# A change to a kernel

A Trainium2 kernel in raw Bass. Each change is traced through the code before it is run; then its result is given, and at the end why.

## The inputs

From the reference program:

~~~python
kernel_name = 'mk_adj_preln_d4_adj_r2_98d958'
~~~

The reference program's inputs, by name, type and shape:

~~~text
x: float32 [5120, 64]
adj: float32 [5120, 5120]
L0_gnn_W_u: float32 [64, 64]
L0_gnn_diag_u: float32 [2048]
L0_gnn_par_u: float32 [2]
L0_gnn_W_i: float32 [64, 64]
L0_gnn_diag_i: float32 [3072]
L0_gnn_par_i: float32 [2]
L0_gnn_ln_gamma: float32 [64]
L0_gnn_ln_beta: float32 [64]
L2_gnn_weights: float32 [4, 64, 64]
L2_gnn_bias: float32 [64]
L3_gnn_W: float32 [64, 64]
L3_gnn_b: float32 [64]
~~~

## The kernel

This version passes the check below. Parts that the changes do not touch are left out, as marked.

~~~python
import concourse.bass as bass
from concourse import mybir
from contextlib import ExitStack
import numpy as np
F32 = mybir.dt.float32
ALU = mybir.AluOpType
ACT = mybir.ActivationFunctionType
AX = mybir.AxisListType
P = 128
N = 5120
D = 64
U = 2048
B = 512
SUB = B // P
NB = N // B
NT = N // P
ROWS = NB // 2
CH = 2 * SUB
PAIR = 2 * B
COLS = NT // 2
PER_ROW = CH // 2
CHUNKS = 6
GW = CHUNKS * P
NG = -(-N // GW)
CHUNKS_LAST = NT - (NG - 1) * CHUNKS
TURN_BANKS = 4
TURN_EARLY = {3: (0, 6), 5: (1, 6), 8: (2, 2)}
BEGUN = 2
SUMS_WITHIN = {5: 0, 7: 1, 10: 2}
SUMS_AHEAD = 4
X_PARTS = [(0, 2), (2, 5), (5, 10)]
PASSES = 5
MOVED_BANK = 3
VECTOR_FROM, VECTOR_LAST = 2, 0
VECTOR_CHUNKS = 1
EARLY_SLOTS = 1
LATE_SLOTS = 4
SLOTS = EARLY_SLOTS + NB + LATE_SLOTS
KEPT = CHUNKS_LAST // 2
ONCE = SLOTS + KEPT
AT_START = [0] + list(range(EARLY_SLOTS + NB, SLOTS)) + [ONCE] + list(range(EARLY_SLOTS + NB - KEPT, EARLY_SLOTS + NB))
OPEN_BANKS = 5
EPS = 1e-5
SQ = 32
STAGE_WORDS = CHUNKS * PAIR
TILE_WORDS = 2 * PAIR
class Chain:
    def __init__(self, eng, sem):
        self.eng, self.sem, self.n = eng, sem, 0
    def step(self, ins):
        ins.then_inc(self.sem, 1)
        self.n += 1
        self.eng.wait_ge(self.sem, self.n)
LAG = [7, 7, 7, 12]
NORM, MAKE = 3, 4
WEIGH = {0: 7, 3: 5}
READY = [11, 4, 4, 8, None]
WEIGHED = (0, 3)
KEPT_FROM = 12
EARLY_FROM, EARLY_EVERY, EARLY_ROWS = 2, 2, 2
def kept_slot(m, j):
    return SLOTS + j if m == 0 else EARLY_SLOTS + (m - 1) * KEPT + j
class Plan:
# ... lines 64 to 66 left out
        self.rows = []
# ... lines 68 to 156 left out
        self.part_no = {row: i for i, row in enumerate(self.part_rows)}
# ... lines 158 to 161 left out
        self.bank, self.bank_before = {}, {}
# ... lines 163 to 194 left out
        for after in range(left - 1, 0, -1):
# ... lines 196 to 203 left out
    def used_no(self, n):
        return self.dual_no[n] if n in self.dual_no else self.own_no[n]
    def row_at(self, step, delay, *passes):
        r = self.ended.get(step - delay)
        return [] if r is None or self.rows[r][0] not in passes else [r]
def gnn_stack(nc, x_d, adj_d, wu_d, du_d, pu_d, wi_d, di_d, pi_d, gam_d, bet_d, w2_d, b2_d, w3_d, b3_d, out_d):
    plan = Plan()
    ctx = ExitStack()
    with ctx:
        def sb(name, shape, dt=F32, stack=ctx):
            return stack.enter_context(nc.sbuf_tensor(name, shape, dt))
        def sem(name):
            return ctx.enter_context(nc.semaphore(name))
        adj_t = nc.dram_tensor("adj_t", (ROWS, P, NT * PAIR), F32, kind="Internal").ap()
        staged = sb("staged", [P, 2 * STAGE_WORDS])
        X = sb("X", [P, NT, D])
        E = sb("E", [P, NT, D])
        t_cur = sb("t_cur", [P, CHUNKS, D])
        t_t = sb("t_t", [P, GW // 2])
        deg_part = sb("deg_part", [P, NT, NG])
        dis = sb("dis", [P, NT])
        diag = sb("diag", [P, NT])
        par = sb("par", [P, 4])
# ... lines 227 to 239 left out
        room = staged[:, 2 * STAGE_WORDS - 4 * B:2 * STAGE_WORDS].rearrange("p (i a d) -> p i a d", i=4, d=D)
        cen = [room[:, i] for i in range(2)]
        sq = [room[:, 2 + i] for i in range(2)]
        with ExitStack() as early:
# ... lines 244 to 248 left out
        R0 = h_flat[:, :].rearrange("p (t d) -> p t d", d=D)
        ego_t = [cen[0][:, i * SUB:(i + 1) * SUB, :].rearrange("p a d -> p (a d)") for i in range(2)]
        S = [cen[1][:, i * SUB:(i + 1) * SUB, :] for i in range(2)]
        diag_rows = t_t[0:NT, 0:P]
        over_last = [sb(f"over_last{j}", [P, TILE_WORDS]) for j in range(NB)]
        over_wide = [sb(f"over_wide{j}", [P, TILE_WORDS]) for j in range(EARLY_SLOTS)]
        R = sb("R", [P, NT, D])
        C12 = sb("C12", [P, 2, NT, D])
        feat_t = sb("feat_t", [P, B])
        part = sb("part", [P, ROWS, B])
        over_staged = [staged[:, j * TILE_WORDS:(j + 1) * TILE_WORDS] for j in range(LATE_SLOTS)]
        y_sb = [staged[:, LATE_SLOTS * TILE_WORDS + i * B:LATE_SLOTS * TILE_WORDS + (i + 1) * B] for i in range(2)]
        c12_flat = C12[:, :, :, :].rearrange("p w t d -> p (w t d)")
        over_c12 = [c12_flat[:, j * TILE_WORDS:(j + 1) * TILE_WORDS] for j in range(KEPT)]
        over_y = staged[:, LATE_SLOTS * TILE_WORDS:(LATE_SLOTS + 1) * TILE_WORDS]
        whole = [w[:, :] for w in over_wide + over_last] + over_staged + over_c12 + [over_y]
        out_rows = sq
        C1, C2 = C12[:, 0], C12[:, 1]
        turned = [ctx.enter_context(nc.psum_tensor(f"turned{i}", [P, B], F32)) for i in range(TURN_BANKS)]
        acc = [ctx.enter_context(nc.psum_tensor(f"acc{i}", [P, B], F32)) for i in range(2)]
        t_acc = ctx.enter_context(nc.psum_tensor("t_acc", [P, B], F32))
        t_rows = ctx.enter_context(nc.psum_tensor("t_rows", [P, B], F32))
        aux = [t_acc, t_rows]
        aux_rows = [a[:, :].rearrange("p (a d) -> p a d", d=D) for a in aux]
        open_bank = [acc[1][:, :], acc[0][:, :]] + [turned[i][:, :] for i in range(OPEN_BANKS - 2)]
        weigh_bank = [turned[TURN_BANKS - 1], t_rows]
        feat_bank = t_rows
        weighed = turned[TURN_BANKS - 1][:, :].rearrange("p (a d) -> p a d", d=D)
        y_rows_bank = t_acc
        z_at = (LATE_SLOTS * TILE_WORDS + 2 * B, LATE_SLOTS * TILE_WORDS + 3 * B)
        z_sb = [staged[:, z:z + B] for z in z_at]
        raw_in = [sem(f"raw_in{s}") for s in range(NB)]
        whole_in = [sem(f"whole_in{s}") for s in range(len(whole))]
        stored = [sem(f"stored{s}") for s in range(2)]
        kept_stored = [sem(f"kept_stored{j}") for j in range(2)]
        early_in = sem("early_in")
        late_in = sem("late_in")
        weights_ready = sem("weights_ready")
        x_in = [sem(f"x_in{i}") for i in range(len(X_PARTS))]
        diag_in = sem("diag_in")
        diag_turned = sem("diag_turned")
        diag_ready = sem("diag_ready")
        made = sem("made")
        chunk_turned = sem("chunk_turned")
        chunk_copied = sem("chunk_copied")
# ... lines 294 to 314 left out
        multiplied = sem("multiplied")
        part_saved = sem("part_saved")
        y_saved = sem("y_saved")
        y_rows = sem("y_rows")
        y_squares = sem("y_squares")
        y_read = sem("y_read")
        rows_ready = sem("rows_ready")
        source_ready = sem("source_ready")
        feat_turned = sem("feat_turned")
        feat_copied = sem("feat_copied")
        feat_mult = sem("feat_mult")
        mult_read = sem("mult_read")
        weigh_saved = sem("weigh_saved")
        x_ready = sem("x_ready")
        deg_ready = sem("deg_ready")
        dis_ready = sem("dis_ready")
        out_ready = sem("out_ready")
        out_stored = [sem(f"out_stored{i}") for i in range(2)]
        dve_step = sem("dve_step")
        pool_step = sem("pool_step")
        adj_v = adj_d.rearrange("(m a p) k -> p m a k", a=SUB, p=P)
        x_v = x_d.rearrange("(t p) d -> p t d", p=P)
        out_v = out_d.rearrange("(m a p) d -> p m a d", a=CH, p=P)
        FEATURES = [R, E, C2, C1, R]
        UNITS = 2 * ROWS
        END_V = 2 * ROWS + 4
        LN_START = [("start", m) for m in range(NB)]
        LN_H = []
        for m in range(ROWS + 1):
            LN_H += [("h", m)] * (m < ROWS) + [("x", m - 1)] * (m >= 1)
        LN_PASS = [(p, m) for p, m in plan.rows if p in WEIGHED]
        LN_NO = {x: i for i, x in enumerate(LN_START + LN_H + LN_PASS)}
        CENTRED_NO = {x: i for i, x in enumerate([x for x in LN_START + LN_H + LN_PASS if x[0] != "h"])}
        Y_READ_NO = {}
        for r, (p, m) in enumerate(plan.rows):
            if p != 2:
                Y_READ_NO[r] = len(Y_READ_NO) + 1
        BY_TENSOR = [r for r, (p, m) in enumerate(plan.rows) if p == 3 or r + 1 == len(plan.rows)]
        BY_VECTOR = [r for r in range(len(plan.rows)) if r not in BY_TENSOR]
        def y_node(r):
            rows = y_rows_bank[:, :] if r in BY_TENSOR else z_sb[r % 2]
            return rows.rearrange("p (a d) -> p a d", d=D)
        def features_no(p, m):
            return m + 1 if p == 0 else ROWS + plan.row_no[p - 1, m] + 1
        def mult_no(r, batch=0):
            q = plan.weigh_no[r]
            return 2 * q + batch + 1 if q < ROWS else ROWS + q + 1
        def read_no(r, batch=0, half=0):
            q = plan.weigh_no[r]
            return 4 * q + 2 * batch + half + 1 if q < ROWS else 3 * ROWS + q + 1
        def wait_loaded(eng, n):
            if n in plan.load_no:
                eng.wait_ge(whole_in[plan.slot[n]], 16 * plan.load_no[n])
        def chunks(g):
            return CHUNKS_LAST if g == NG - 1 else CHUNKS
        def chunk_no(g, u, i):
            return g * (UNITS * CHUNKS) + u * chunks(g) + i
        def unit_no(g, u):
            return g * UNITS + u
        def raw_of(g, m):
            return raw_last[:, m] if g == NG - 1 else raw[:, m]
        def pair_no(g, m):
            return g * ROWS + m
        def staged_pair(g, m):
            i = pair_no(g, m) % 2
            return staged[:, i * STAGE_WORDS:(i + 1) * STAGE_WORDS]
        def turned_into(g, u):
            if g == NG - 1:
                return whole[kept_slot(u // 2, u % 2)]
            half = STAGE_WORDS // 2
            return staged_pair(g, u // 2)[:, u % 2 * half:(u % 2 + 1) * half]
        def stored_by(g, u):
            if g == NG - 1:
                return kept_stored[u % 2], 16 * (u // 2 + 1)
            p = pair_no(g, u // 2)
            return stored[p % 2], 16 * (p // 2 + 1)
        def by_vector(g, m):
            return m < VECTOR_LAST if g == NG - 1 else pair_no(g, m) >= VECTOR_FROM
        def banks(g, m):
            return range(2 * chunks(g) - 2 * VECTOR_CHUNKS * by_vector(g, m))
        def is_moved(g, m, j):
            return j == MOVED_BANK and 0 < pair_no(g, m) < (NG - 1) * ROWS and not by_vector(g, m)
        PAIRS = [(g, m) for g in range(NG) for m in range(ROWS)]
        TURNS = [(g, m, j) for g, m in PAIRS for j in banks(g, m)]
        TURN_NO = {x: n for n, x in enumerate(TURNS)}
        MOVED_NO = {x: n + 1 for n, x in enumerate(x for x in TURNS if is_moved(*x))}
        COPIED_NO = {x: n + 1 for n, x in enumerate(x for x in TURNS if not is_moved(*x))}
        VECTOR_NO = {x: n + 1 for n, x in enumerate(x for x in PAIRS if by_vector(*x))}
        def last_turn(g, m, u):
            return [j for j in banks(g, m) if u == 1 or j < chunks(g)][-1]
        def wait_turned(eng, g, m):
            eng.wait_ge(chunk_turned, TURN_NO[g, m, banks(g, m)[-1]] + 1)
            if by_vector(g, m):
                eng.wait_ge(vector_turned, VECTOR_NO[g, m])
        def wait_copied(eng, g, m, u=1):
            eng.wait_ge(chunk_copied, COPIED_NO[g, m, last_turn(g, m, u)])
            if (g, m, MOVED_BANK) in MOVED_NO:
                eng.wait_ge(bank_moved, MOVED_NO[g, m, MOVED_BANK])
            if u == 1 and by_vector(g, m):
                eng.wait_ge(vector_turned, VECTOR_NO[g, m])
        def wait_stage_free(eng, g, m):
            p = pair_no(g, m) - 2
            if g < NG - 1 and p >= 0:
                eng.wait_ge(stored[p % 2], 16 * (p // 2 + 1))
                eng.wait_ge(used, 2 * p + 2)
        def sums_of(g, i):
            ahead = [(0, SUMS_AHEAD + 2 * i + j) for j in range(2)] if g == 0 else []
            behind = [(g + 1, 2 * i - 2 + j) for j in range(2)] if i >= 1 else [(g, NB - 2 + j) for j in range(2)]
            return [x for x in ahead if x[1] < NB] + [x for x in behind if 0 < x[0] < NG]
        PAIR_SUMS = [x for g in range(NG) for i in range(ROWS) for x in sums_of(g, i)]
        ACT_SUMS = [x for x in PAIR_SUMS if 0 < x[0] < NG - 1 or x[0] == NG - 1 and x[1] % 2 == 1 and x[1] < NB - 2]
        SUMS = [(0, m) for m in range(SUMS_AHEAD)] + [x for x in PAIR_SUMS if x not in ACT_SUMS]
        SUM_NO = {x: i + 1 for i, x in enumerate(SUMS)}
        ACT_SUM_NO = {x: SUB * (i + 1) for i, x in enumerate(ACT_SUMS)}
        def wait_summed(eng, g, m):
            if (g, m) in SUM_NO:
                eng.wait_ge(deg_summed, SUM_NO[g, m])
            else:
                eng.wait_ge(act_summed, ACT_SUM_NO[g, m])
        def of(m):
            return slice(m * SUB, (m + 1) * SUB)
        def of_pair(m):
            return slice(m * CH, (m + 1) * CH)
        def over_features(v, n=CH):
            return v.unsqueeze(2).broadcast_to([P, n, D])
        def over_nodes(v, n=CH):
            return v[:, :].unsqueeze(1).broadcast_to([P, n, D])
        def every_other(v, batch, odd):
            return v[:, batch * SUB:(batch + 1) * SUB, :].rearrange("p (i e) d -> p i e d", e=2)[:, :, odd, :]
        def weigh_view(odd):
            return weigh_bank[odd][:, :].rearrange("p (i w d) -> p i w d", i=2, w=4)
        ego_turning = [acc[0][:, 0:SUB * D], t_rows[:, 0:SUB * D]]
        ego_product = acc[1][:, 0:SUB * D].rearrange("p (a d) -> p a d", d=D)
        N_STEPS = plan.steps
        TOTAL_UNITS = NG * UNITS
# ... lines 450 to 452 left out
            def load_x(i):
                t = slice(X_PARTS[i][0] * SUB, X_PARTS[i][1] * SUB)
                sp.dma_start(X[:, t, :], x_v[:, t, :]).then_inc(x_in[i], 16)
            def load_first(m):
                sp.dma_start(raw[:, m], adj_v[:, m, :, 0:GW]).then_inc(raw_in[m], 16)
# ... lines 458 to 465 left out
            def store(g, m):
                wait_copied(sp, g, m)
                at = g * CHUNKS * PAIR
                sp.dma_start(adj_t[m, :, at:at + STAGE_WORDS], staged_pair(g, m)).then_inc(stored_by(g, 2 * m)[0], 16)
            def store_kept(u):
                wait_copied(sp, NG - 1, u // 2, u % 2)
                at = (NG - 1) * CHUNKS * PAIR + u % 2 * TILE_WORDS
                sp.dma_start(adj_t[u // 2, :, at:at + TILE_WORDS], turned_into(NG - 1, u)).then_inc(stored_by(NG - 1, u)[0], 16)
            def load_next(g, m):
                wait_turned(sp, g, m // 2)
                wait_summed(sp, g, m)
                src = adj_v[:, m, :, (g + 1) * GW:(g + 1) * GW + chunks(g + 1) * P]
                sp.dma_start(raw_of(g + 1, m), src).then_inc(raw_in[m], 16)
            def load_turned(n):
                p, m, k, dual = plan.tiles[n]
                j = plan.slot[n]
                sp.dma_start(whole[j], adj_t[m, :, k * TILE_WORDS:(k + 1) * TILE_WORDS]).then_inc(whole_in[j], 16)
            def first_load(n):
                p, m, k, dual = plan.tiles[n]
                g = (2 * k + 1) // CHUNKS
                for u in (2 * m, 2 * m + 1):
                    sp.wait_ge(*stored_by(g, u))
                load_turned(n)
# ... lines 489 to 524 left out
        def _(pe):
            def multiply(v, t, tile, count, bank, start, stop):
                for c in range(count):
                    for h in range(2):
                        last = nc.tensor.matmul(bank[h * D:(h + 1) * D, :], v[:, t + c, :],
                                                tile[:, (2 * c + h) * B:(2 * c + h + 1) * B],
                                                start=start and c == 0, stop=stop and c == count - 1)
                return last
            def products_for_t(g, m):
                pe.wait_ge(raw_in[m], g * 16 + 16)
                columns = chunks(g) * P // 2
                for a in range(SUB):
                    for h in range(2):
                        last = nc.tensor.matmul(t_acc[h * D:(h + 1) * D, 0:columns], E[:, m * SUB + a, :],
                                                raw_of(g, m)[:, a, h * columns:(h + 1) * columns],
                                                start=(m == 0 and a == 0), stop=(m == NB - 1 and a == SUB - 1))
                if m == NB - 1:
                    last.then_inc(t_done, 1)
            def wait_bank(x):
                if x in MOVED_NO:
                    pe.wait_ge(bank_moved, MOVED_NO[x])
                else:
                    pe.wait_ge(chunk_copied, COPIED_NO[x])
            def turn_banks(g, m, some):
                for j in some:
                    n = TURN_NO[g, m, j]
                    if n >= TURN_BANKS:
                        wait_bank(TURNS[n - TURN_BANKS])
                    c, h = divmod(j, 2)
                    for a in range(SUB):
                        b, sub = divmod(2 * a + h, SUB)
                        last = nc.tensor.transpose(turned[n % TURN_BANKS][:, a * P:(a + 1) * P],
                                                   raw_of(g, 2 * m + b)[:, sub, c * P:(c + 1) * P], ident[:, :])
                    last.then_inc(chunk_turned, 1)
            def turn_unit(g, u, some):
                turn_banks(g, u // 2, [u % 2 * chunks(g) + i for i in some if u % 2 * chunks(g) + i in banks(g, u // 2)])
            pe.wait_ge(made, 3)
            pe.wait_ge(diag_in, 16 * 2)
            nc.tensor.transpose(t_rows[:, 0:NT], diag_rows, ident[0:NT, 0:NT]).then_inc(diag_turned, 1)
            for m in range(NB + 2):
                if m < NB:
# ... lines 566 to 570 left out
                    for i in range(2):
                        last = nc.tensor.transpose(ego_turning[m % 2][:, i * P:(i + 1) * P],
                                                   S[m % 2][:, 2 * i:2 * i + 2, :].rearrange("p a d -> p (a d)"), ident[:, :])
                    last.then_inc(ego_turned, 1)
                if 1 <= m <= NB:
                    r = m - 1
# ... lines 577 to 581 left out
                    for i in range(2):
                        last = nc.tensor.matmul(ego_product[:, 2 * i:2 * i + 2, :], ego_t[r % 2][:, i * P:(i + 1) * P],
                                                w_in[:, 0 if r * B < U else 1, :], start=True, stop=True)
                    last.then_inc(ego_mult, 1)
                if m >= 2:
                    pe.wait_ge(e_ready, m - 1)
# ... lines 588 to 590 left out
            def turn_t(g):
                pe.wait_ge(t_copied, g + 1)
                for b in range(chunks(g) // 2):
                    last = nc.tensor.transpose(t_rows[:, b * P:(b + 1) * P], t_t[:, b * P:(b + 1) * P], ident[:, :])
                last.then_inc(t_turned, 1)
            def rows_of_h(m):
                pe.wait_ge(h_added, (NG - 1) * ROWS + m + 1)
                if m >= 2:
                    pe.wait_ge(squared, LN_NO["h", m - 2] + 1)
                for a in range(SUB):
                    last = nc.tensor.matmul(aux[m % 2][:, a * P:(a + 1) * P], h_acc[:, m, a * P:(a + 1) * P],
                                            centring[:, :], start=True, stop=True)
                last.then_inc(h_rows, 1)
            def product_for_h(g, u):
                pair = pair_no(g, u // 2)
                if u % 2 == 0 and pair >= 2:
                    pe.wait_ge(h_added, pair - 1)
                multiply(t_cur, u % 2 * (chunks(g) // 2), turned_into(g, u), chunks(g) // 2, acc[pair % 2],
                         u % 2 == 0, u % 2 == 1).then_inc(used, 1)
# ... lines 610 to 643 left out
            def open_wait(group):
                before = plan.bank_before[group]
                if before and before[0] == "own":
                    pe.wait_ge(y_saved, plan.row_no[before[1:]] + 1)
                elif before:
                    pe.wait_ge(part_saved, plan.part_no[before[1:]] + 1)
            for s in range(N_STEPS):
                if s == 1:
# ... lines 652 to 654 left out
                n = plan.step_tile[s]
                if n is not None:
                    p, m, k, dual = plan.tiles[n]
                    wait_loaded(pe, n)
                    pe.wait_ge(rows_ready, features_no(p, k // PER_ROW))
                    first, last_one = plan.first_own[p, m] == n, plan.last_own[p, m] == n
                    if first:
                        open_wait(("own", p, m))
                    multiply(FEATURES[p], 2 * k, whole[plan.slot[n]], 2, open_bank[plan.bank["own", p, m]], first, last_one) \
                        .then_inc(multiplied, 1)
                for r in [r for r in plan.row_at(s, 1, *range(PASSES)) if r in BY_TENSOR]:
                    pe.wait_ge(y_saved, r + 1)
                    if r > BY_TENSOR[0]:
                        pe.wait_ge(y_read, Y_READ_NO[BY_TENSOR[BY_TENSOR.index(r) - 1]])
                    for a in range(SUB):
                        last = nc.tensor.transpose(y_rows_bank[:, a * P:(a + 1) * P], y_sb[r % 2][:, a * P:(a + 1) * P],
                                                   ident[:, :])
                    last.then_inc(y_rows, 1)
                for r in [r for p in WEIGHED for r in plan.row_at(s, WEIGH[p], p)]:
                    q = plan.weigh_no[r]
                    pe.wait_ge(source_ready, q + 1)
                    if q >= 1:
                        pe.wait_ge(mult_read, read_no(r) - 1)
                        pe.wait_ge(weigh_saved, 4 * min(q, ROWS))
                    for i in range(SUB):
                        last = nc.tensor.transpose(feat_bank[:, i * P:(i + 1) * P],
                                                   cen[r % 2][:, 2 * i:2 * i + 2, :].rearrange("p a d -> p (a d)"), ident[:, :])
                    last.then_inc(feat_turned, 1)
                for batch in range(2):
                    for r in plan.row_at(s, WEIGH[0] + 1 + batch, 0):
                        q = plan.weigh_no[r]
                        pe.wait_ge(feat_copied, q + 1)
# ... lines 687 to 691 left out
                        for i in range(2):
                            for odd in range(2):
                                rows = slice(odd * D, (odd + 1) * D)
                                nodes = slice((2 * batch + i) * P, (2 * batch + i + 1) * P)
                                last = nc.tensor.matmul(weigh_bank[odd][:, i * 4 * D:(i + 1) * 4 * D], feat_t[rows, nodes],
                                                        w0123[rows, :, :].rearrange("p w d -> p (w d)"), start=True, stop=True)
                        last.then_inc(feat_mult, 1)
                for r in plan.row_at(s, WEIGH[3] + 1, 3):
                    pe.wait_ge(feat_copied, plan.weigh_no[r] + 1)
                    for i in range(SUB):
                        last = nc.tensor.matmul(weighed[:, 2 * i:2 * i + 2, :], feat_t[:, i * P:(i + 1) * P], w3[:, :],
                                                start=True, stop=True)
                    last.then_inc(feat_mult, 1)
                for n in plan.duals_in.get(s, []):
                    p, m, k, _ = plan.tiles[n]
# ... lines 707 to 711 left out
                    if first:
                        open_wait(("dual",) + row)
                    multiply(FEATURES[p + 1], 2 * k, whole[plan.slot[n]], 2, open_bank[plan.bank[("dual",) + row]], first, last_one) \
                        .then_inc(multiplied, 1)
        @block.scalar
        def _(act):
            def square(row, v, out):
                if row[0] == "h":
                    act.wait_ge(h_rows, row[1] + 1)
                else:
                    act.wait_ge(centred, CENTRED_NO[row] + 1)
                nc.scalar.activation(out, v, ACT.Square).then_inc(squared, 1)
            def copy_ego(m):
                act.wait_ge(ego_turned, m + 1)
                if m >= 2:
                    act.wait_ge(ego_mult, m - 1)
                nc.scalar.activation(ego_t[m % 2], ego_turning[m % 2], ACT.Copy).then_inc(ego_copied, 1)
# ... lines 729 to 745 left out
            def copy_unit(g, u, some):
                copy_banks(g, u // 2, [u % 2 * chunks(g) + i for i in some if u % 2 * chunks(g) + i in banks(g, u // 2)])
# ... lines 748 to 753 left out
            act.wait_ge(diag_turned, 1)
            nc.scalar.activation(diag[:, :], t_rows[:, 0:NT], ACT.Copy).then_inc(diag_ready, 1)
            for m in range(NB + 2):
                if m < NB:
# ... lines 758 to 768 left out
            def copy_t(g):
                act.wait_ge(t_done, g + 1)
                if g > 0:
                    act.wait_ge(t_turned, g)
                    act.wait_ge(act_summed, SUB * len([x for k in range(g) for i in range(ROWS) for x in sums_of(k, i) if x in ACT_SUM_NO]))
                columns = chunks(g) * P // 2
                nc.scalar.activation(t_t[:, 0:columns], t_acc[:, 0:columns], ACT.Copy).then_inc(t_copied, 1)
            def sum_rows(g, m):
                act.wait_ge(raw_in[m], g * 16 + 16)
                for a in range(SUB):
                    n = ACT_SUM_NO[g, m] - SUB + a
                    if n >= 2:
                        act.wait_ge(act_summed, n - 1)
                    nc.scalar.activation(passed[n % 2][:, 0:chunks(g) * P], raw_of(g, m)[:, a, :], ACT.Copy,
                                         accum_out=deg_part[:, m * SUB + a, g:g + 1]).then_inc(act_summed, 1)
            def take_t(g):
                act.wait_ge(t_turned, g + 1)
                if g > 0:
                    act.wait_ge(used, g * UNITS)
                half = chunks(g) // 2
                nc.scalar.activation(t_cur[:, 0:2 * half, :].rearrange("p (h b) d -> p b h d", h=2),
                                     t_rows[:, 0:half * P].rearrange("p (b h d) -> p b h d", b=half, h=2), ACT.Copy) \
                    .then_inc(t_ready, 1)
            def end_of_layer(v):
                m = (v - 2) // 2
                if v % 2 == 0 and 0 <= m < ROWS:
                    act.wait_ge(h_rows, m + 1)
                    nc.scalar.activation(E[:, of_pair(m), :], aux_rows[m % 2], ACT.Copy)
                    if m >= 2:
                        act.wait_ge(var_ready, LN_NO["h", m - 2] + 1)
                    square(("h", m), aux_rows[m % 2], sq[m % 2][:, :, :])
                m = (v - 4) // 2
                if v % 2 == 0 and 0 <= m < ROWS:
                    if m >= 2:
                        act.wait_ge(var_ready, LN_NO["x", m - 2] + 1)
                    square(("x", m), E[:, of_pair(m), :], cen[m % 2][:, :, :])
            def group(g):
                for i in range(ROWS):
# ... lines 807 to 834 left out
            for s in range(N_STEPS):
                if UNITS + s <= END_V:
                    end_of_layer(UNITS + s)
                for p, m in plan.parts_in.get(s, []):
                    act.wait_ge(multiplied, plan.dual_no[plan.last_dual[p, m]])
                    act.wait_ge(y_saved, plan.row_no[p - 1, m] + 1)
                    nc.scalar.activation(part[:, m, :], open_bank[plan.bank["dual", p, m]], ACT.Copy).then_inc(part_saved, 1)
                for r in plan.row_at(s, NORM, *WEIGHED):
                    square(plan.rows[r], cen[r % 2][:, :, :], sq[r % 2][:, :, :])
                for r in [r for p in WEIGHED for r in plan.row_at(s, WEIGH[p], p)]:
                    q = plan.weigh_no[r]
                    act.wait_ge(feat_turned, q + 1)
                    if q >= 1:
                        act.wait_ge(feat_mult, mult_no(r) - 1)
                    nc.scalar.activation(feat_t[:, :], feat_bank[:, :], ACT.Copy).then_inc(feat_copied, 1)
                for batch in range(2):
                    for r in plan.row_at(s, WEIGH[0] + 1 + batch, 0):
                        p, m = plan.rows[r]
                        act.wait_ge(feat_mult, mult_no(r, batch))
                        for half, odd in enumerate((1, 0)):
                            if half == 1:
                                act.wait_ge(mult_read, read_no(r, batch, 0))
                            rows = C12[:, :, m * CH + batch * SUB:m * CH + (batch + 1) * SUB, :] \
                                .rearrange("p w (i e) d -> p w i e d", e=2)
                            nc.scalar.activation(rows[:, :, :, odd, :],
                                                 weigh_view(odd)[:, :, 1:3, :].rearrange("p i w d -> p w i d"), ACT.Copy) \
                                .then_inc(weigh_saved, 1)
                for r in plan.row_at(s, 4, 4):
                    p, m = plan.rows[r]
                    act.wait_ge(out_ready, m + 1)
                    act.dma_start(out_v[:, m], out_rows[m % 2][:, :, :]).then_inc(out_stored[m % 2], 16)
            for i in range(2):
                act.wait_ge(out_stored[i], 16 * len(range(i, ROWS, 2)))
        @block.vector
        def _(dve):
            chain = Chain(dve, dve_step)
            stt = nc.vector.scalar_tensor_tensor
            def centre(row, v, t, out):
                n = t.stop - t.start
                chain.step(nc.vector.tensor_reduce(total[:, t], v, AX.X, ALU.add))
                stt(out, over_features(total[:, t], n), -1.0 / D, v, ALU.mult, ALU.add).then_inc(centred, 1)
            def variance(row, squares, t):
                dve.wait_ge(squared, LN_NO[row] + 1)
                chain.step(nc.vector.tensor_reduce(rstd[:, t], squares, AX.X, ALU.add))
                nc.vector.tensor_scalar(rstd[:, t], rstd[:, t], 1.0 / D, EPS, ALU.mult, ALU.add).then_inc(var_ready, 1)
            def relu_norm(row, c, t, out):
                dve.wait_ge(pow_ready, LN_NO[row] + 1)
                return stt(out, c, 0.0, over_features(rstd[:, t], t.stop - t.start), ALU.max, ALU.mult)
            def sum_rows(g, m):
                dve.wait_ge(raw_in[m], g * 16 + 16)
                nc.vector.tensor_reduce(deg_part[:, of(m), g], raw_of(g, m), AX.X, ALU.add).then_inc(deg_summed, 1)
            for i in range(NB + 4):
                for j, (first, _) in enumerate(X_PARTS):
# ... lines 888 to 893 left out
                if 0 <= i - 2 < NB:
                    m = i - 2
                    chain.step(relu_norm(("start", m), R0[:, of(m), :], of(m), R0[:, of(m), :]))
                    if m == 0:
                        dve.wait_ge(early_in, 16 * 6)
                        chain.step(nc.vector.tensor_tensor(par[:, 0:1], par[:, 0:1], par[:, 1:2], ALU.mult))
                        chain.step(nc.vector.tensor_tensor(par[:, 2:3], par[:, 2:3], par[:, 3:4], ALU.mult))
                        dve.wait_ge(diag_ready, 1)
                    if m >= 2:
                        dve.wait_ge(ego_turned, m - 1)
                    nc.vector.tensor_tensor(S[m % 2], R0[:, of(m), :], over_features(diag[:, of(m)], SUB),
                                            ALU.mult).then_inc(ego_ready, 1)
                if 0 <= i - 4 < NB:
                    m = i - 4
                    dve.wait_ge(ego_mult, m + 1)
                    stt(E[:, of(m), :], ego_product, par[:, 0:1] if m * B < U else par[:, 2:3], R0[:, of(m), :],
                        ALU.mult, ALU.add).then_inc(e_ready, 1)
                if i in SUMS_WITHIN:
                    sum_rows(0, SUMS_WITHIN[i])
            for m in range(len(SUMS_WITHIN), SUMS_AHEAD):
                sum_rows(0, m)
            def add_h(g, m):
                pair = g * ROWS + m
                dve.wait_ge(used, 2 * pair + 2)
                if g == 0:
                    if m == 0:
                        dve.wait_ge(res_added, 1)
                    ins = nc.vector.tensor_copy(h_acc[:, m, :], acc[pair % 2][:, :])
                else:
                    if m == 0:
                        dve.wait_ge(h_added, g * ROWS)
                    ins = nc.vector.tensor_tensor(h_acc[:, m, :], acc[pair % 2][:, :], h_acc[:, m, :], ALU.add)
                ins.then_inc(h_added, 1)
            def end_of_layer(v):
                m = (v - 2) // 2
                if v % 2 == 0 and 0 <= m < ROWS:
                    variance(("h", m), sq[m % 2][:, :, :], of_pair(m))
                m = (v - 4) // 2
                if v % 2 == 0 and 0 <= m < ROWS:
                    variance(("x", m), cen[m % 2][:, :, :], of_pair(m))
                m = (v - 6) // 2
                if v % 2 == 0 and 0 <= m < ROWS:
                    relu_norm(("x", m), E[:, of_pair(m), :], of_pair(m), R[:, of_pair(m), :]).then_inc(rows_ready, 1)
                m = (v - 3) // 2
                if v % 2 == 1 and 0 <= m < ROWS:
                    dve.wait_ge(x_ready, m + 1)
                    centre(("x", m), X[:, of_pair(m), :], of_pair(m), E[:, of_pair(m), :])
            def move_bank(g, m):
                x = (g, m, MOVED_BANK)
                if x in MOVED_NO:
                    u, i = divmod(MOVED_BANK, chunks(g))
                    dve.wait_ge(chunk_turned, TURN_NO[x] + 1)
                    wait_stage_free(dve, g, m)
                    nc.vector.tensor_copy(turned_into(g, 2 * m + u)[:, i * B:(i + 1) * B],
                                          turned[TURN_NO[x] % TURN_BANKS][:, :]).then_inc(bank_moved, 1)
            def turn_chunk(g, m):
                if by_vector(g, m):
# ... lines 951 to 958 left out
                    half, c = chunks(g) // 2, chunks(g) - 1
                    rows = raw_flat if g < NG - 1 else raw_flat[:, 0:NB * SUB * CHUNKS_LAST * P]
                    src = rows[:, :].rearrange("p (m a h k) -> p m h a k", m=ROWS, h=2, k=chunks(g) * P)[:, m]
                    dst = turned_into(g, 2 * m + 1)[:, (half - 1) * PAIR:half * PAIR].rearrange("p (h a n) -> p h a n", h=2, a=SUB)
                    for q in range(4):
                        for b in range(4):
                            last = nc.vector.transpose(dst[b * SQ:(b + 1) * SQ, :, :, q * SQ:(q + 1) * SQ],
                                                       src[q * SQ:(q + 1) * SQ, :, :, c * P + b * SQ:c * P + (b + 1) * SQ])
                    last.then_inc(vector_turned, 1)
            def group(g):
                for i in range(ROWS):
                    after = (g, i + 1) if i + 1 < ROWS else (g + 1, 0)
                    move_bank(*after)
                    turn_chunk(*after)
                    for x in sums_of(g, i):
                        if x in SUM_NO:
                            sum_rows(*x)
                    add_h(g, i)
            def last_group():
                g = NG - 1
                for u in range(UNITS):
                    if u % 2 == 1:
                        add_h(g, u // 2)
                    if u == 0:
                        for x in sums_of(g, 0):
                            sum_rows(*x)
                    end_of_layer(u)
            for g in range(NG - 1):
                group(g)
            dve.wait_ge(late_in, 16 * 8)
            last_group()
            dve.wait_ge(deg_summed, len(SUMS))
            dve.wait_ge(act_summed, SUB * len(ACT_SUMS))
            nc.vector.tensor_reduce(dis[:, :], deg_part[:, :, :], AX.X, ALU.add).then_inc(deg_ready, 1)
            def turn_squares(r):
                src = y_sb[r % 2].rearrange("p (a b n) -> p a b n", b=4, n=SQ)
                dst = z_sb[r % 2].rearrange("p (a h e c) -> p a h e c", h=2, e=2, c=SQ)
                for h in range(2):
                    for e in range(2):
                        q = 2 * h + e
                        for b in range(4):
                            last = nc.vector.transpose(dst[b * SQ:(b + 1) * SQ, :, h, e, :],
                                                       src[q * SQ:(q + 1) * SQ, :, b, :])
                last.then_inc(y_squares, 1)
            for s in range(N_STEPS):
                if UNITS + s <= END_V:
                    end_of_layer(UNITS + s)
                for batch in (1, 0):
                    for r in plan.row_at(s, WEIGH[0] + 1 + batch, 0):
                        p, m = plan.rows[r]
                        dve.wait_ge(feat_mult, mult_no(r, batch))
                        e, x = E[:, of_pair(m), :], X[:, of_pair(m), :]
                        for half, odd in enumerate((0, 1)):
                            if half == 1:
                                dve.wait_ge(weigh_saved, read_no(r, batch, 0))
                            ins = nc.vector.tensor_copy(every_other(e, batch, odd), weigh_view(odd)[:, :, 3, :])
                            if (batch, half) == (1, 1):
                                ins.then_inc(rows_ready, 1)
                            v = every_other(x, batch, odd)
                            nc.vector.tensor_tensor(v, weigh_view(odd)[:, :, 0, :], v, ALU.add).then_inc(mult_read, 1)
                        dve.wait_ge(mult_read, read_no(r, batch, 1))
                for r in plan.row_at(s, WEIGH[3] + 1, 3):
                    p, m = plan.rows[r]
                    dve.wait_ge(feat_mult, mult_no(r))
                    f = R[:, of_pair(m), :]
                    nc.vector.tensor_tensor(f, weighed, over_nodes(b3), ALU.add).then_inc(mult_read, 1)
                    dve.wait_ge(mult_read, read_no(r))
                    dve.wait_ge(dis_ready, 1)
                    nc.vector.tensor_tensor(f, f, over_features(dis[:, of_pair(m)]), ALU.mult).then_inc(rows_ready, 1)
                for r in plan.row_at(s, MAKE, *WEIGHED):
                    p, m = plan.rows[r]
                    relu_norm((p, m), cen[r % 2][:, :, :], of_pair(m), cen[r % 2][:, :, :]).then_inc(source_ready, 1)
                    if p == 0:
                        x = X[:, of_pair(m), :]
                        chain.step(nc.vector.tensor_tensor(x, x, over_nodes(b2), ALU.add))
                for r in plan.row_at(s, NORM, *WEIGHED):
                    variance(plan.rows[r], sq[r % 2][:, :, :], of_pair(plan.rows[r][1]))
                for r in plan.row_at(s, 2, *range(PASSES)):
                    p, m = plan.rows[r]
                    x = X[:, of_pair(m), :]
                    if r in BY_TENSOR:
                        dve.wait_ge(y_rows, BY_TENSOR.index(r) + 1)
                    else:
                        dve.wait_ge(y_squares, BY_VECTOR.index(r) + 1)
                    node = y_node(r)
                    if p in WEIGHED:
                        nc.vector.tensor_tensor(x, node, x, ALU.add).then_inc(y_read, 1)
                        dve.wait_ge(y_read, Y_READ_NO[r])
                        centre((p, m), x, of_pair(m), cen[r % 2][:, :, :])
                    elif p == 1:
                        c = C2[:, of_pair(m), :]
                        dve.wait_ge(weigh_saved, 4 * ROWS)
                        stt(c, node, 2.0, c, ALU.mult, ALU.add).then_inc(rows_ready, 1)
                        stt(x, node, -2.0, x, ALU.mult, ALU.add).then_inc(y_read, 1)
                        dve.wait_ge(y_read, Y_READ_NO[r])
                    elif p == 2:
                        c = C1[:, of_pair(m), :]
                        stt(c, node, 2.0, c, ALU.mult, ALU.add).then_inc(rows_ready, 1)
                    else:
                        o = cen[r % 2][:, :, :]
                        nc.vector.tensor_tensor(o, node, R[:, of_pair(m), :], ALU.add).then_inc(y_read, 1)
                        dve.wait_ge(y_read, Y_READ_NO[r])
                        chain.step(stt(o, o, 0.0, over_features(dis[:, of_pair(m)]), ALU.max, ALU.mult))
                        if m >= 2:
                            dve.wait_ge(out_stored[m % 2], 16 * (m // 2))
                        nc.vector.tensor_tensor(out_rows[m % 2][:, :, :], o, x, ALU.add).then_inc(out_ready, 1)
                for r in plan.row_at(s, 1, *range(PASSES)):
                    p, m = plan.rows[r]
                    dve.wait_ge(multiplied, plan.own_no[plan.last_own[p, m]])
                    if r - 2 in BY_TENSOR:
                        dve.wait_ge(y_rows, BY_TENSOR.index(r - 2) + 1)
                    bank = open_bank[plan.bank["own", p, m]]
                    if (p, m) in plan.part_no:
                        dve.wait_ge(part_saved, plan.part_no[p, m] + 1)
                        ins = nc.vector.tensor_tensor(y_sb[r % 2], bank, part[:, m, :], ALU.add)
                    else:
                        ins = nc.vector.tensor_copy(y_sb[r % 2], bank)
                    ins.then_inc(y_saved, 1)
                    if r in BY_VECTOR:
                        dve.wait_ge(y_saved, r + 1)
                        turn_squares(r)
        @block.gpsimd
        def _(pool):
            op = nc.gpsimd
            chain = Chain(pool, pool_step)
            chain.step(op.memset(ident[:, :], 0.0))
            op.affine_select(out=ident[:, :], in_=ident[:, :], compare_op=ALU.not_equal, fill=1.0, base=0,
                             pattern=[[-1, P]], channel_multiplier=1).then_inc(made, 1)
            chain.step(op.memset(w3[:, :], 0.0))
            op.memset(w_in[:, :, :], 0.0).then_inc(made, 1)
            chain.step(op.memset(minus_half[:, :], -0.5))
            chain.step(op.memset(centring[:, :], 0.0))
            chain.step(op.memset(centring[0:D, 0:D], -1.0 / D))
            chain.step(op.memset(centring[D:2 * D, D:2 * D], -1.0 / D))
            pool.wait_ge(made, 2)
            op.tensor_tensor(centring[:, :], centring[:, :], ident[:, :], ALU.add).then_inc(made, 1)
            def raise_variances(rows, t):
                for row in rows:
                    pool.wait_ge(var_ready, LN_NO[row] + 1)
                    v = rstd[:, t(row[1])]
                    op.tensor_tensor(v, v, minus_half[:, t(0)], ALU.pow).then_inc(pow_ready, 1)
            raise_variances(LN_START, of)
            pool.wait_ge(e_ready, NB)
            op.tensor_tensor(X[:, :, :], X[:, :, :], R0, ALU.add).then_inc(res_added, 1)
            pool.wait_ge(res_added, 1)
            pool.wait_ge(late_in, 16 * 8)
            chain.step(op.tensor_tensor(X[:, :, :], X[:, :, :], bet[:, :].unsqueeze(1).broadcast_to([P, NT, D]), ALU.add))
            op.tensor_tensor(w0123[:, 0:2, :], w0123[:, 0:2, :], w0123[:, 2:4, :], ALU.subtract).then_inc(weights_ready, 1)
            for row in LN_H:
                raise_variances([row], of_pair)
                if row[0] == "h":
                    m = row[1]
                    e, x = E[:, of_pair(m), :], X[:, of_pair(m), :]
                    pool.wait_ge(pow_ready, LN_NO[row] + 1)
                    chain.step(op.tensor_tensor(e, e, over_features(rstd[:, of_pair(m)]), ALU.mult))
                    chain.step(op.tensor_tensor(e, e, over_nodes(gam), ALU.mult))
                    op.tensor_tensor(x, x, e, ALU.add).then_inc(x_ready, 1)
            pool.wait_ge(deg_ready, 1)
            chain.step(op.tensor_scalar(dis[:, :], dis[:, :], 1.0, None, ALU.add))
            chain.step(op.tensor_scalar(diag[:, :], dis[:, :], 0.0, None, ALU.is_equal))
            chain.step(op.tensor_tensor(dis[:, :], dis[:, :], diag[:, :], ALU.add))
            chain.step(op.tensor_tensor(dis[:, :], dis[:, :], minus_half[:, :], ALU.pow))
            chain.step(op.tensor_scalar(diag[:, :], diag[:, :], -1.0, 1.0, ALU.mult, ALU.add))
            op.tensor_tensor(dis[:, :], dis[:, :], diag[:, :], ALU.mult).then_inc(dis_ready, 1)
            raise_variances(LN_PASS, of_pair)
_INS = ['x', 'adj', 'L0_gnn_W_u', 'L0_gnn_diag_u', 'L0_gnn_par_u', 'L0_gnn_W_i', 'L0_gnn_diag_i', 'L0_gnn_par_i',
        'L0_gnn_ln_gamma', 'L0_gnn_ln_beta', 'L2_gnn_weights', 'L2_gnn_bias', 'L3_gnn_W', 'L3_gnn_b']
def kernel(**inputs):
    import numpy as _np
    import concourse.bacc as _bacc
    from concourse import mybir as _mybir
    from concourse.bass_utils import run_bass_kernel_spmd as _run
    nc = _bacc.Bacc("TRN2", target_bir_lowering=False, num_devices=1)
    arrays, args = {}, []
    for name in _INS:
        a = _np.ascontiguousarray(inputs[name])
        arrays[f"in_{name}_dram"] = a
        args.append(nc.dram_tensor(f"in_{name}_dram", a.shape, _mybir.dt.from_np(a.dtype), kind="ExternalInput").ap())
    out = nc.dram_tensor("out_dram", (N, D), _mybir.dt.float32, kind="ExternalOutput").ap()
    gnn_stack(nc, *args, out)
    r = _run(nc, [arrays], core_ids=[0])
    return r.results[0]["out_dram"]
~~~

## The check

Each version is built for the chip and then run in the instruction-level simulator with its race detector on. The run must end, and the outputs must be finite and agree with the reference within bounds. A version can fail by a data race, a semaphore race, a deadlock, NaN or inf, wrong values, a read of memory that it has not written, or a refusal by the build. The simulator fills memory that was never written with NaN and refuses most reads of bytes that still belong to an earlier tile.

## Change 1, to the kernel above

~~~diff
--- before.py
+++ after.py
@@ -275,6 +275,7 @@
         feat_bank = t_rows
         weighed = turned[TURN_BANKS - 1][:, :].rearrange("p (a d) -> p a d", d=D)
         y_rows_bank = t_acc
+        last_half_bank = t_rows
         z_at = (LATE_SLOTS * TILE_WORDS + 2 * B, LATE_SLOTS * TILE_WORDS + 3 * B)
         z_sb = [staged[:, z:z + B] for z in z_at]
         raw_in = [sem(f"raw_in{s}") for s in range(NB)]
@@ -330,6 +331,10 @@
         dis_ready = sem("dis_ready")
         out_ready = sem("out_ready")
         out_stored = [sem(f"out_stored{i}") for i in range(2)]
+        half_saved = sem("half_saved")
+        half_rows = sem("half_rows")
+        half_scaled = sem("half_scaled")
+        half_ready = sem("half_ready")
         dve_step = sem("dve_step")
         pool_step = sem("pool_step")
         adj_v = adj_d.rearrange("(m a p) k -> p m a k", a=SUB, p=P)
@@ -349,6 +354,12 @@
         for r, (p, m) in enumerate(plan.rows):
             if p != 2:
                 Y_READ_NO[r] = len(Y_READ_NO) + 1
+        LAST_ROW = len(plan.rows) - 1
+        LAST_PAIR = plan.rows[LAST_ROW][1]
+        LAST_O = cen[LAST_ROW % 2]
+        HALF = CH // 2
+        def half_nodes(h, base=0):
+            return slice(base + h * HALF, base + (h + 1) * HALF)
         BY_TENSOR = [r for r, (p, m) in enumerate(plan.rows) if p == 3 or r + 1 == len(plan.rows)]
         BY_VECTOR = [r for r in range(len(plan.rows)) if r not in BY_TENSOR]
         def y_node(r):
@@ -667,7 +678,11 @@
                     if r > BY_TENSOR[0]:
                         pe.wait_ge(y_read, Y_READ_NO[BY_TENSOR[BY_TENSOR.index(r) - 1]])
                     for a in range(SUB):
-                        last = nc.tensor.transpose(y_rows_bank[:, a * P:(a + 1) * P], y_sb[r % 2][:, a * P:(a + 1) * P],
+                        if r == LAST_ROW and a == SUB // 2:
+                            last.then_inc(half_rows, 1)
+                            pe.wait_ge(half_saved, 1)
+                        bank = last_half_bank if r == LAST_ROW and a >= SUB // 2 else y_rows_bank
+                        last = nc.tensor.transpose(bank[:, a * P:(a + 1) * P], y_sb[r % 2][:, a * P:(a + 1) * P],
                                                    ident[:, :])
                     last.then_inc(y_rows, 1)
                 for r in [r for p in WEIGHED for r in plan.row_at(s, WEIGH[p], p)]:
@@ -861,10 +876,18 @@
                                 .then_inc(weigh_saved, 1)
                 for r in plan.row_at(s, 4, 4):
                     p, m = plan.rows[r]
-                    act.wait_ge(out_ready, m + 1)
-                    act.dma_start(out_v[:, m], out_rows[m % 2][:, :, :]).then_inc(out_stored[m % 2], 16)
+                    if r == LAST_ROW:
+                        act.wait_ge(half_ready, 1)
+                        act.dma_start(out_v[:, m, half_nodes(0)], out_rows[m % 2][:, half_nodes(0), :]) \
+                            .then_inc(out_stored[m % 2], 16)
+                        act.wait_ge(out_ready, m + 1)
+                        act.dma_start(out_v[:, m, half_nodes(1)], out_rows[m % 2][:, half_nodes(1), :]) \
+                            .then_inc(out_stored[m % 2], 16)
+                    else:
+                        act.wait_ge(out_ready, m + 1)
+                        act.dma_start(out_v[:, m], out_rows[m % 2][:, :, :]).then_inc(out_stored[m % 2], 16)
             for i in range(2):
-                act.wait_ge(out_stored[i], 16 * len(range(i, ROWS, 2)))
+                act.wait_ge(out_stored[i], 16 * (len(range(i, ROWS, 2)) + (i == LAST_PAIR % 2)))
         @block.vector
         def _(dve):
             chain = Chain(dve, dve_step)
@@ -1000,6 +1023,23 @@
                             last = nc.vector.transpose(dst[b * SQ:(b + 1) * SQ, :, h, e, :],
                                                        src[q * SQ:(q + 1) * SQ, :, b, :])
                 last.then_inc(y_squares, 1)
+            def finish_last_row():
+                r, m, o = LAST_ROW, LAST_PAIR, LAST_O
+                for h in range(2):
+                    if h == 0:
+                        dve.wait_ge(half_rows, 1)
+                    else:
+                        dve.wait_ge(y_rows, BY_TENSOR.index(r) + 1)
+                    node = (y_rows_bank, last_half_bank)[h].rearrange("p (a d) -> p a d", d=D)
+                    v, t = half_nodes(h), half_nodes(h, m * CH)
+                    chain.step(nc.vector.tensor_tensor(o[:, v, :], node[:, v, :], R[:, t, :], ALU.add))
+                    ins = stt(o[:, v, :], o[:, v, :], 0.0, over_features(dis[:, t], HALF), ALU.max, ALU.mult)
+                    if h == 0:
+                        ins.then_inc(half_scaled, 1)
+                chain.step(ins)
+                dve.wait_ge(out_stored[m % 2], 16 * (m // 2))
+                nc.vector.tensor_tensor(out_rows[m % 2][:, half_nodes(1), :], o[:, half_nodes(1), :],
+                                        X[:, half_nodes(1, m * CH), :], ALU.add).then_inc(out_ready, 1)
             for s in range(N_STEPS):
                 if UNITS + s <= END_V:
                     end_of_layer(UNITS + s)
@@ -1033,7 +1073,10 @@
                         chain.step(nc.vector.tensor_tensor(x, x, over_nodes(b2), ALU.add))
                 for r in plan.row_at(s, NORM, *WEIGHED):
                     variance(plan.rows[r], sq[r % 2][:, :, :], of_pair(plan.rows[r][1]))
-                for r in plan.row_at(s, 2, *range(PASSES)):
+                for r in plan.row_at(s, 2, PASSES - 1):
+                    if r == LAST_ROW:
+                        finish_last_row()
+                for r in [r for r in plan.row_at(s, 2, *range(PASSES)) if r != LAST_ROW]:
                     p, m = plan.rows[r]
                     x = X[:, of_pair(m), :]
                     if r in BY_TENSOR:
@@ -1068,6 +1111,16 @@
                     if r - 2 in BY_TENSOR:
                         dve.wait_ge(y_rows, BY_TENSOR.index(r - 2) + 1)
                     bank = open_bank[plan.bank["own", p, m]]
+                    if r == LAST_ROW:
+                        dve.wait_ge(part_saved, plan.part_no[p, m] + 1)
+                        for h in range(2):
+                            columns = slice(h * B // 2, (h + 1) * B // 2)
+                            ins = nc.vector.tensor_tensor(y_sb[r % 2][:, columns], bank[:, columns],
+                                                          part[:, m, columns], ALU.add)
+                            if h == 0:
+                                ins.then_inc(y_saved, 1)
+                        ins.then_inc(half_saved, 1)
+                        continue
                     if (p, m) in plan.part_no:
                         dve.wait_ge(part_saved, plan.part_no[p, m] + 1)
                         ins = nc.vector.tensor_tensor(y_sb[r % 2], bank, part[:, m, :], ALU.add)
@@ -1121,6 +1174,11 @@
             chain.step(op.tensor_scalar(diag[:, :], diag[:, :], -1.0, 1.0, ALU.mult, ALU.add))
             op.tensor_tensor(dis[:, :], dis[:, :], diag[:, :], ALU.mult).then_inc(dis_ready, 1)
             raise_variances(LN_PASS, of_pair)
+            m = LAST_PAIR
+            pool.wait_ge(half_scaled, 1)
+            pool.wait_ge(out_stored[m % 2], 16 * (m // 2))
+            op.tensor_tensor(out_rows[m % 2][:, half_nodes(0), :], LAST_O[:, half_nodes(0), :],
+                             X[:, half_nodes(0, m * CH), :], ALU.add).then_inc(half_ready, 1)
 _INS = ['x', 'adj', 'L0_gnn_W_u', 'L0_gnn_diag_u', 'L0_gnn_par_u', 'L0_gnn_W_i', 'L0_gnn_diag_i', 'L0_gnn_par_i',
         'L0_gnn_ln_gamma', 'L0_gnn_ln_beta', 'L2_gnn_weights', 'L2_gnn_bias', 'L3_gnn_W', 'L3_gnn_b']
 def kernel(**inputs):
~~~

### Trace

1. The diff, hunk by hunk:
   - `last_half_bank = t_rows` is a second name for an existing PSUM bank.
   - Four semaphores are added: half_saved, half_rows, half_scaled, half_ready.
   - Constants LAST_ROW, LAST_PAIR, LAST_O, HALF=4 and `half_nodes` are added.
   - PE: the last row's transposes a=2,3 go to t_rows, with half_rows and a wait on half_saved between the halves.
   - ACT: two output DMAs for the last row, and a larger final out_stored count.
   - DVE: `finish_last_row`, a changed delay-2 dispatch, and y_sb saved in two halves.
   - Pool: the final add for half 0, with half_ready.

2. Numbers. NB=10, ROWS=5, CH=8, SUB=4, B=512, P=128. The `out_ready` wait of `m+1` implies that pass 4 is finished in order m=0..4. With 25 rows, LAST_ROW=24 and LAST_PAIR=4, so y_sb[0], cen[0] and out_rows[0]=sq[0] are used. The construction of plan.rows is left out. Node slices are 0:4 and 4:8 locally, 32:36 and 36:40 in X, R and dis. `over_features(dis[:, t], HALF)` broadcasts [P,4] to [P,4,64], which fits.

3. Saving y in halves. Columns are 0:256, then 256:512. Half 0 increments y_saved to 25, half 1 increments half_saved to 1. Can PE read half 1 too early? PE waits `y_saved, r + 1` = 25, then a=0,1 read columns 0:256. At a=2 it executes `pe.wait_ge(half_saved, 1)` and then reads 256:512. The DVE write of the second half and the PE read of the first touch disjoint bytes. The `continue` skips the ordinary save with its y_saved increment, which the two halves replace, and `turn_squares`, and row 24 is in BY_TENSOR by its second clause, so nothing is lost.

4. Old contents of y_sb[0]. Row 22 used it. If it is a pass 4 row, `turn_squares(22)` read it on the same engine, and DVE waited y_squares for it at its delay 2. If it were a tensor row, the retained `r - 2 in BY_TENSOR` wait covers PE's read. Later y_saved waiters such as open_wait would need a row after 24, and none exists.

5. The hunk assumes `(4, 4) in plan.part_no`, because it indexes `plan.part_no[p, m]` without the test. The part_rows lines are left out. PE does form dual products for p+1, which makes pass 4 parts possible, but the printed lines do not settle the membership. No verdict is drawn from it.

6. PE incrementing. For a=2, `last.then_inc(half_rows, 1)` attaches to the a=1 transpose, since the new instruction is not yet made. The a=3 transpose carries y_rows. Matmuls complete in program order according to the Trainium skill's TensorE page, so half_rows covers a=0 and a=1, and y_rows covers all four. Each transpose has one increment.

7. Is t_rows free at that moment? Its users in the pass loop are feat_bank and weigh_bank[1]. The ACT copy out of feat_bank is followed by feat_copied, which PE awaited before the last pass 3 product. The pass 0 readers on DVE and ACT are covered by PE's `mult_read` and `weigh_saved` waits before later feature transposes. The open banks are acc[1], acc[0] and turned[0..2], not t_rows. Nothing unfinished touches the bank.

8. Bank collision. The PSUM page of the Trainium skill says that two engines on one bank and quadrant at once raise an error even at disjoint columns. While DVE reads t_acc for half 0, PE writes t_rows: different banks. DVE reads t_rows only after the final y_rows increment, and PE then has nothing more to write there. DVE's save of half 1 reads the own open bank, which PE finished before `multiplied` reached its count. The overlap is therefore harmless.

9. t_acc before row 24: PE keeps the wait on y_read for the previous tensor row. The last row no longer increments y_read. Who would need it? Only the next BY_TENSOR row or DVE's own removed path, and neither exists after 24.

10. `finish_last_row`, h=0: wait half_rows 1, read t_acc columns 0:256, add R[:, 32:36], chain step and wait, then stt in place with half_scaled. h=1: wait y_rows, read t_rows columns 256:512, which is `node[:, 4:8]`, matching a=2,3. Its add is chained too, then `chain.step(ins)` waits for its stt before the last add reads o. The same-engine read-after-write is closed for both halves. One PSUM operand per instruction is legal.

11. `(y_rows_bank, last_half_bank)[h].rearrange(...)` calls rearrange on the tensor itself, while other lines first take `[:, :]`. Is that legal? Slicing a tensor and reshaping a tensor are both described as ways to obtain an access pattern; the printed code has no direct precedent. This leaves a residual doubt rather than a fault.

12. Pool's add. It waits half_scaled, so cen[0][:, 0:4] is complete. X[:, 32:36] was last written by DVE in pass 3 with y_read, which DVE awaited before going on, so half_scaled carries that order. DVE meanwhile writes cen[0][:, 4:8] and sq[0][:, 4:8], disjoint from Pool's 0:4. All Pool operands are SBUF. Pool reaches this after LN_PASS, which needs only pass 0 and 3 rows, so it cannot block them.

13. sq[0] reuse. DMAs for m=0 and m=2 bring out_stored[0] to 32. Both Pool and DVE wait 16*(4//2)=32 before writing their halves. Could the new half DMA satisfy DVE's wait falsely? It is issued after half_ready, hence after Pool saw 32, so 32 always means that both earlier stores landed.

14. Output. ACT waits half_ready, stores nodes 0:4, waits out_ready 5, stores 4:8. out_ready had 4 from m=0..3, and DVE's last add makes 5. The two DMAs share out_stored[0], but the only later wait is 16*(3+1)=64, the total of four stores. out_stored[1] remains 32. The DMA page's warning about intermediate counts is not triggered.

15. Deadlock by hand. DVE saves half 0, then half 1, without waiting on PE's half. PE emits half_rows, sees half_saved, emits y_rows. DVE scales half 0, Pool adds, ACT stores, DVE finishes. DVE's wait for out_stored 32 depends on ACT's store of m=2, which precedes ACT's half_ready wait. No cycle. In the delay-2 dispatch `row_at` gives at most one row, and row 24 is excluded from the second loop, so it is handled once.

16. Weighing. No race, lost count or wrong slice appears on the printed lines. The riskiest new access is the PE write into t_rows beside DVE's read of t_acc, closed by the bank split and by `dve.wait_ge(y_rows, BY_TENSOR.index(r) + 1)`. The unseen part_no entry and the direct rearrange remain as small doubts. The forecast is a pass.

Verdict before the run: it passes the check (chance of passing: 82 in 100).

### Result

The version passed the check. It also gave the right result on a Trainium2 chip.

## Why change 1 passed

A near version failed with a data race:

~~~text
PsumBankConflict: PSUM bank conflict (core 0): DVE READ(t_acc) and the earlier PE WRITE(t_acc) both use PSUM bank 6, partitions 0-31, and nothing orders them: the earlier instruction is PE instruction #4541 and engine DVE is only synchronized with PE instructions through #4539.
Prior Instruction I-7049 :  PE Matmult out=[dt.float32@t_acc_set+384:[[512, 128], [1, 128]]] in=[dt.float32@ident_set:[[128, 128], [1, 128]], dt.float32@staged_set+8576:[[12288, 128], [1, 128]]] start_tensor_calc=True stop_tensor_calc=True is_transpose=True tile_size=(128, 128) tile_position=(0, 0)  update:S[y_rows]++1
[cut]
~~~

From that version to this one:

~~~diff
--- before.py
+++ after.py
@@ -276,4 +276,5 @@
         weighed = turned[TURN_BANKS - 1][:, :].rearrange("p (a d) -> p a d", d=D)
         y_rows_bank = t_acc
+        last_half_bank = t_rows
         z_at = (LATE_SLOTS * TILE_WORDS + 2 * B, LATE_SLOTS * TILE_WORDS + 3 * B)
         z_sb = [staged[:, z:z + B] for z in z_at]
@@ -681,5 +682,6 @@
                             last.then_inc(half_rows, 1)
                             pe.wait_ge(half_saved, 1)
-                        last = nc.tensor.transpose(y_rows_bank[:, a * P:(a + 1) * P], y_sb[r % 2][:, a * P:(a + 1) * P],
+                        bank = last_half_bank if r == LAST_ROW and a >= SUB // 2 else y_rows_bank
+                        last = nc.tensor.transpose(bank[:, a * P:(a + 1) * P], y_sb[r % 2][:, a * P:(a + 1) * P],
                                                    ident[:, :])
                     last.then_inc(y_rows, 1)
@@ -1024,5 +1026,4 @@
             def finish_last_row():
                 r, m, o = LAST_ROW, LAST_PAIR, LAST_O
-                node = y_node(r)
                 for h in range(2):
                     if h == 0:
@@ -1030,4 +1031,5 @@
                     else:
                         dve.wait_ge(y_rows, BY_TENSOR.index(r) + 1)
+                    node = (y_rows_bank, last_half_bank)[h].rearrange("p (a d) -> p a d", d=D)
                     v, t = half_nodes(h), half_nodes(h, m * CH)
                     chain.step(nc.vector.tensor_tensor(o[:, v, :], node[:, v, :], R[:, t, :], ALU.add))
~~~

The easiest place to break is the overlap inside the last row. PE turns half 1 while DVE already adds half 0 out of PSUM. `half_rows` rises on transpose a=1, and `half_saved` only tells PE that `y_sb` is filled. Nothing makes PE wait for DVE's read. The line that keeps it right is `bank = last_half_bank if r == LAST_ROW and a >= SUB // 2 else y_rows_bank`: a=2 and a=3 go to `t_rows`, while DVE reads `t_acc`. DVE takes `t_rows` only after `dve.wait_ge(y_rows, BY_TENSOR.index(r) + 1)`, raised by a=3.

The near version wrote all four transposes to `t_acc`. Its message names the write at `t_acc_set+384`, column 3*128, so a=3, with `update:S[y_rows]++1`. Its input `staged_set+8576` is 8192 + 384, `y_sb[0]` at a=3. DVE was synchronized only through #4539, which fits a=1, two instructions before #4541. The DVE read is the half 0 add, because the half 1 add waits for the `y_rows` increment that #4541 itself raises.

Disjoint columns did not help. The message applies the rule per bank and partitions, and the Trainium skill's PSUM page says that two engines in one bank and quadrant collide even at disjoint columns. In this version, the weigh products in `t_rows` belong to the pass 0 rows and its last feature transposes to the pass 3 rows, so both are over by the last row.

The trace in hindsight. The forecast was right, and step 8 decided it: the halves lie in different banks, and `t_rows` is read only after `y_rows`. Step 6 says "Each transpose has one increment". In the last row only a=1 (`half_rows`) and a=3 (`y_rows`) carry one; a=0 and a=2 carry none, and the order holds all the same. Steps 2 and 5 rested on the left-out plan. The near message's offset 8576 confirms `y_sb[0]` for step 2, and the completed run settles that the last row has a `part_no` entry. It also settles step 11: `rearrange` directly on a PSUM tensor builds. The counts recompute: 32 before the reuse of `sq[0]`, 64 at the end, and `out_ready` 5.

To carry over. When a PSUM result is split so that one engine reads the first half while PE still writes the second, check that the halves lie in different banks or quadrants, or that a wait orders the read and the later writes; disjoint columns do not suffice. For a borrowed bank, find its last reader and the wait that covers it.
